# A change to a kernel

A Trainium2 kernel in Tile for eight cores. Each change is traced through the code before it is run; then its result is given, and at the end why.

## The inputs

From the reference program:

~~~python
kernel_name = 'mk_conv_seq_d1_conv_nchw512_3e84c6'
def setup_float32(seed: int = 0):
    np.random.seed(seed)
    _w = jnp.asarray
    def _rec_inputs():
        import jax
        import jax.numpy as jnp
        _gk = jax.random.key(0)
        x = -0.0001732 + 1 * jax.random.normal(jax.random.fold_in(_gk, 1), (4, 512, 48, 48), jnp.float32)
        return x
    x = _rec_inputs()
    def _L0_conv_setup():
        import math
        import jax, jax.numpy as jnp
        import numpy as np
        EPS = 1e-05
        NUM_GROUPS = 32
        def _group_norm(x, scale, bias):
            b, c, h, w = x.shape
            xr = x.reshape(b, NUM_GROUPS, c // NUM_GROUPS, h, w)
            mean = xr.mean(axis=(2, 3, 4), keepdims=True)
            var = xr.var(axis=(2, 3, 4), keepdims=True)
            xn = ((xr - mean) * jax.lax.rsqrt(var + EPS)).reshape(b, c, h, w)
            return xn * scale[None, :, None, None] + bias[None, :, None, None]
        key = jax.random.key(0)
        ks = jax.random.split(key, 4)
        B, C, H, W = (4, 512, 48, 48)
        return {'x': jax.random.normal(ks[0], (B, C, H, W), dtype=jnp.float32), 'gn_scale': jnp.ones((C,), dtype=jnp.float32), 'gn_bias': jnp.zeros((C,), dtype=jnp.float32), 'qkv_w': jax.random.normal(ks[1], (3 * C, C), dtype=jnp.float32) * (1.0 / math.sqrt(C)), 'qkv_b': jnp.zeros((3 * C,), dtype=jnp.float32), 'proj_w': jax.random.normal(ks[2], (C, C), dtype=jnp.float32) * (1.0 / math.sqrt(C)), 'proj_b': jnp.zeros((C,), dtype=jnp.float32), 'num_heads': 8}
    _L0_conv_all = _L0_conv_setup()
    _L0_conv_in = {k: v for k, v in _L0_conv_all.items() if k in ('gn_scale', 'gn_bias', 'qkv_w', 'qkv_b', 'proj_w', 'proj_b', )}
    del _L0_conv_all
    return {
        "x": x,
        "L0_conv_gn_scale": _L0_conv_in["gn_scale"],
        "L0_conv_gn_bias": _L0_conv_in["gn_bias"],
        "L0_conv_qkv_w": _L0_conv_in["qkv_w"],
        "L0_conv_qkv_b": _L0_conv_in["qkv_b"],
        "L0_conv_proj_w": _L0_conv_in["proj_w"],
        "L0_conv_proj_b": _L0_conv_in["proj_b"],
    }
def setup_inputs():
    return {k: jnp.asarray(v).astype(jnp.bfloat16) for k, v in setup_float32(0).items()}
~~~

## The kernel

This version passes the check below.

~~~python
import numpy as np
from concourse import mybir
import concourse.bass as bass
from concourse.libnrt import PhysicalAddress, get_dma_mask_from_physical, logical_to_physical_core_id
from concourse.masks import make_identity
BF = mybir.dt.bfloat16
F16 = mybir.dt.float16
F32 = mybir.dt.float32
I32 = mybir.dt.int32
ACT = mybir.ActivationFunctionType
ALU = mybir.AluOpType
ET = mybir.EngineType
AX = mybir.AxisListType
T = 1152
NT = T // 128
CHUNKS = [(0, 256), (256, 256), (512, 256), (768, 256), (1024, 128)]
VW = 65
KV = T + NT * 2 * VW
SCALE = float(np.float16(1.0 / np.sqrt(np.sqrt(64.0)))) ** 2
GROUP = [list(range(8))]
def input_shard_spec():
    return {"x": (("core_a", "core_b"), None, "hbm", None)}
def _phys(arm, rank):
    lg = arm.logical - arm.logical % 8 + rank
    return logical_to_physical_core_id(lg, arm.node_id_4 & 1, trn_type="TRN2")
def _route(arm, rank, engines=16):
    me, to = arm.pa.phys, _phys(arm, rank)
    free = get_dma_mask_from_physical(me, to)
    mine = [e for e in range(16) if free >> e & 1][:engines]
    pa = PhysicalAddress.from_phys(to)
    return dict(pid=pa.pnc, routing_id=pa.rid, dma_engine_mask=sum(1 << e for e in mine)), len(mine)
def kernel(tc, ins, outs):
    nc = tc.nc
    x_in = ins["x"][0].rearrange("(ct p) h w -> p ct (h w)", p=128)
    gsc, gbi = ins["L0_conv_gn_scale"], ins["L0_conv_gn_bias"]
    qkv_w, qkv_b = ins["L0_conv_qkv_w"], ins["L0_conv_qkv_b"]
    proj_w, proj_b = ins["L0_conv_proj_w"], ins["L0_conv_proj_b"]
    out = outs[0]
    import contextlib
    with contextlib.ExitStack() as es:
        P = lambda name, bufs: es.enter_context(tc.sbuf_pool(name=name, bufs=bufs))
        cst = P("cst", 1)
        wpool = P("wnat", 4)
        ppool = P("pexp", 9)
        npool = P("norm", 2)
        spool = P("small", 1)
        apool = P("aT", 3)
        S_ps = es.enter_context(tc.psum_pool(name="S", bufs=2))
        F_ps = es.enter_context(tc.psum_pool(name="F", bufs=1))
        A_ps = es.enter_context(tc.psum_pool(name="A", bufs=1))
        x_sb = cst.tile([128, 4, T], BF, name="x_sb")
        xn = cst.tile([128, 4, T], BF, name="xn")
        wT = [cst.tile([128, 4, 384], BF, name=f"wT{h}") for h in range(4)]
        pT = cst.tile([128, 4, 512], BF, name="pT")
        q_sb = [cst.tile([128, T], F16, name=f"q{h}") for h in range(4)]
        kv_own = [cst.tile([128, KV], F16, name=f"kvo{h}") for h in range(4)]
        kv_par = [cst.tile([128, KV], F16, name=f"kvp{h}") for h in range(4)]
        y_sb = [cst.tile([128, 4, w], BF, name=f"y{c}") for c, (_, w) in enumerate(CHUNKS)]
        recv = [cst.tile([128, 7, 4 * w], BF, name=f"recv{c}") for c, (_, w) in enumerate(CHUNKS)]
        stat = cst.tile([128, 8], F32, name="stat")
        stat_par = cst.tile([128, 8], F32, name="stat_par")
        ident = cst.tile([128, 128], BF, name="ident")
        G = cst.tile([128, 128], F32, name="G")
        vecs = cst.tile([128, 32], F32, name="vecs")
        vb = cst.tile([128, 512], BF, name="vb")
        rows = cst.tile([20, 128], BF, name="rows")
        colf = cst.tile([128, 20], F32, name="colf")
        cc = es.enter_context(tc.collective(
            replica_groups=GROUP, sems=10,
            shared_outs=[stat_par[:]] + [t[:] for t in kv_par] + [t[:] for t in recv]))
        sems = cc.sems
        w_view = qkv_w.rearrange("(s h p) c -> p h s c", s=3, h=4, p=128)
        pw_view = proj_w.rearrange("(o p) c -> p o c", p=128)
        for ct in range(4):
            nc.sync.dma_start(out=x_sb[:, ct, :], in_=x_in[:, ct, :])
        wn = [None] * 4
        def load_w(h):
            wn[h] = wpool.tile([128, 3, 512], BF, name=f"wn{h}", tag="wn")
            if h > 1:
                nc.gpsimd.tensor_copy(wn[h][:, 0, 0:1], stat_par[:, 0:1])
            nc.sync.dma_start(out=wn[h][:], in_=w_view[:, h])
        load_w(0)
        nc.sync.dma_start(out=rows[0:4, :], in_=gsc.rearrange("(c p) -> c p", p=128))
        nc.sync.dma_start(out=rows[4:8, :], in_=gbi.rearrange("(c p) -> c p", p=128))
        nc.sync.dma_start(out=rows[8:16, :], in_=qkv_b[0:1024].rearrange("(c p) -> c p", p=128))
        nc.sync.dma_start(out=rows[16:20, :], in_=proj_b.rearrange("(c p) -> c p", p=128))
        nc.sync.dma_start(out=vb[:], in_=qkv_b[1024:1536].rearrange("(o c) -> o c", o=1).broadcast_to([128, 512]))
        load_w(1)
        pwn = wpool.tile([128, 4, 512], BF, name="pwn", tag="pwn", bufs=1)
        one = spool.tile([128, 1], F32, name="one")
        nc.vector.memset(one[:], 1.0)
        seen = spool.tile([128, 2, 1], F32, name="seen")
        warm = spool.tile([128, 1], F32, name="warm")
        nc.scalar.activation(out=warm[:], in_=one[:], func=ACT.Sqrt)
        make_identity(nc, ident[:])
        nc.gpsimd.memset(G[:], 1.0 / 32.0)
        Gv = G[:].rearrange("p (g c) -> p g c", c=16)
        nc.gpsimd.affine_select(out=Gv, in_=Gv, compare_op=ALU.is_ge, fill=0.0, base=0,
                                pattern=[[-16, 8], [0, 16]], channel_multiplier=1)
        nc.gpsimd.affine_select(out=Gv, in_=Gv, compare_op=ALU.is_ge, fill=0.0, base=15,
                                pattern=[[16, 8], [0, 16]], channel_multiplier=-1)
        for h in range(4):
            ones = kv_own[h][:, T:].rearrange("p (j d) -> p j d", d=VW)[:, :, 64:65]
            nc.gpsimd.memset(ones, 1.0)
        bn = spool.tile([128, 4, 3, 6], F32, name="bn")
        mv = spool.tile([128, 4, 2], F32, name="mv")
        junk = spool.tile([128, T], BF, name="junk")
        acc = spool.tile([128, 2], F32, name="acc")
        sq = spool.tile([128, 4], F32, name="sq")
        st = stat[:].rearrange("p (c k) -> p c k", k=2)
        nc.scalar.activation(out=junk[:], in_=x_sb[:, 1, :], func=ACT.Identity, accum_out=acc[:, 0:1])
        nc.scalar.activation(out=junk[:], in_=x_sb[:, 1, :], func=ACT.Square, accum_out=acc[:, 1:2])
        for ct in (0, 2, 3):
            for c in range(3):
                nc.vector.bn_stats(out=bn[:, ct, c, :], in_=x_sb[:, ct, c * 384:(c + 1) * 384])
            nc.vector.bn_aggr(out=mv[:, ct, :], in_=bn[:, ct])
            nc.vector.scalar_tensor_tensor(out=st[:, ct, 1:2], in0=mv[:, ct, 0:1], scalar=mv[:, ct, 0:1],
                                           in1=mv[:, ct, 1:2], op0=ALU.mult, op1=ALU.add)
            nc.gpsimd.tensor_copy(st[:, ct, 0:1], mv[:, ct, 0:1])
        nc.gpsimd.tensor_scalar(out=st[:, 1, :], in0=acc[:], scalar1=1.0 / T, scalar2=0.0, op0=ALU.mult, op1=ALU.add)
        def send_pair(dst, src, sem):
            for arm in tc.SwitchCoreId([ET.Pool], n=128):
                r, n = _route(arm, arm.logical % 8 ^ 1)
                assert n == 16
                cc.remote_dma(dst, src, remote_sem=sem, **r)
            cc.wait_inc(sem, 16, acquire=[dst])
        send_pair(stat_par[:], stat[:], sems[0])
        load_w(2)
        load_w(3)
        nc.gpsimd.tensor_copy(pwn[:, 0, 0:1], stat_par[:, 0:1])
        nc.sync.dma_start(out=pwn[:], in_=pw_view)
        def slot(dt=F32, n=512, s=False):
            if s:
                return S_ps.tile([128, 2, n], dt, name="S", tag="S")
            return F_ps.tile([128, 2, n], dt, name="F", tag="F")
        def normalize(ct, lo, n, eng):
            o, i_ = xn[:, ct, lo:lo + n], x_sb[:, ct, lo:lo + n]
            if eng is nc.scalar:
                nc.scalar.activation(out=o, in_=i_, func=ACT.Identity, scale=ga[:, ct:ct + 1], bias=gb[:, ct:ct + 1])
            else:
                eng.tensor_scalar(out=o, in0=i_, scalar1=ga[:, ct:ct + 1], scalar2=gb[:, ct:ct + 1],
                                  op0=ALU.mult, op1=ALU.add)
        with tc.manual_schedule(engines={ET.PE, ET.Activation}):
            def w_transpose(h, s=False):
                ps = slot(BF, 1024, s)
                psf = ps[:].rearrange("p a b -> p (a b)")
                def piece(k):
                    for ct in range(4):
                        o = (k * 4 + ct) * 128
                        nc.tensor.transpose(psf[:, o:o + 128], wn[h][:, k, ct * 128:(ct + 1) * 128], ident[:])
                def drain(k, copy):
                    copy(wT[h][:, :, k * 128:(k + 1) * 128],
                         psf[:, k * 512:(k + 1) * 512].rearrange("p (c o) -> p c o", c=4))
                return piece, drain
            def w_fill(h):
                st = {}
                def first():
                    st["f"] = w_transpose(h)
                    st["f"][0](0)
                def last():
                    st["f"][0](2)
                    for k in range(3):
                        st["f"][1](k, nc.vector.tensor_copy)
                return [first, lambda: st["f"][0](1), last]
            def p_fill(half):
                st = {}
                def go(a):
                    ps = st["p"]
                    for o in range(4):
                        nc.tensor.transpose(ps[:, a, o * 128:(o + 1) * 128],
                                            pwn[:, o, (2 * half + a) * 128:(2 * half + a + 1) * 128], ident[:])
                def first():
                    st["p"] = slot(BF, 1024)
                    go(0)
                def last():
                    go(1)
                    nc.vector.tensor_copy(pT[:, 2 * half:2 * half + 2, :], st["p"][:, :, 0:512])
                return [first, last]
            cps = slot(BF, 1024, True)
            nc.tensor.transpose(cps[:, 0, 0:20], rows[:], ident[0:20, 0:20])
            nc.scalar.copy(colf[:], cps[:, 0, 0:20])
            gam, bet, bqk, pbf = colf[:, 0:4], colf[:, 4:8], colf[:, 8:16], colf[:, 16:20]
            tr, dr = w_transpose(0, True)
            for k in range(3):
                tr(k)
                dr(k, nc.scalar.copy)
            tr, dr = w_transpose(1, True)
            for k in range(3):
                tr(k)
                dr(k, nc.scalar.copy)
            def warm_up(n):
                for _ in range(n):
                    nc.tensor.matmul(wps[:, 0, 0:512], lhsT=ident[:], rhs=x_sb[:, 0, 0:512], start=True, stop=True)
            wps = slot()
            warm_up(2)
            gps = A_ps.tile([128, 512], F32, name="av0")
            nc.tensor.matmul(gps[:, 0:8], lhsT=G[:], rhs=stat[:], start=True, stop=False)
            nc.tensor.matmul(gps[:, 0:8], lhsT=G[:], rhs=stat_par[:], start=False, stop=True)
            warm_up(5)
            sm4 = lambda name: spool.tile([128, 4], F32, name=name)
            gm = spool.tile([128, 4, 2], F32, name="gm")
            nc.vector.tensor_copy(gm[:], gps[:, 0:8].rearrange("p (c k) -> p c k", k=2))
            msq, var, sd, rs, ga, mg, nb, gb = map(sm4, ["msq", "var", "sd", "rs", "ga", "mg", "nb", "gb"])
            nc.vector.tensor_tensor(out=msq[:], in0=gm[:, :, 0], in1=gm[:, :, 0], op=ALU.mult)
            nc.vector.tensor_tensor(out=var[:], in0=gm[:, :, 1], in1=msq[:], op=ALU.subtract)
            nc.vector.tensor_scalar(out=var[:], in0=var[:], scalar1=0.0, scalar2=1e-5, op0=ALU.max, op1=ALU.add)
            nc.scalar.activation(out=sd[:], in_=var[:], func=ACT.Sqrt)
            nc.scalar.activation(out=warm[:], in_=sd[:, 0:1], func=ACT.Exp, scale=-1.0)
            nc.vector.tensor_tensor(out=mg[:], in0=gm[:, :, 0], in1=gam, op=ALU.mult)
            nc.vector.reciprocal(out=rs[:], in_=sd[:])
            nc.vector.tensor_tensor(out=ga[:], in0=rs[:], in1=gam, op=ALU.mult)
            nc.vector.tensor_tensor(out=nb[:], in0=rs[:], in1=mg[:], op=ALU.mult)
            nc.vector.tensor_tensor(out=gb[:], in0=bet, in1=nb[:], op=ALU.subtract)
            for ct in range(4):
                normalize(ct, 0, 256, nc.scalar if ct == 3 else nc.vector)
            for ct in range(4):
                normalize(ct, 512, 640, nc.gpsimd)
            ROWS = [slice(0, 64), slice(64, 128)]
            def order(ps):
                nc.vector.tensor_copy(seen[:], ps[:, :, 0:1])
            def proj_fill(jobs, per, full=False, act="", s=False):
                st = {}
                ops = []
                for flip in range(1 if full else 2):
                    for ct in range(4):
                        for i in range(max(map(len, jobs))):
                            ops.append((ct, flip, i))
                def mm(ct, flip, i):
                    for r in range(2):
                        b = r ^ flip
                        if i >= len(jobs[b]):
                            continue
                        rw, (kind, h, a, n) = slice(0, 128) if full else ROWS[r], jobs[b][i]
                        o = sum(j[3] for j in jobs[b][:i])
                        dst = st["ps"][:, b, o:o + n]
                        if kind == "v":
                            e0 = 256 + (a % 128)
                            lhsT, rhs = xn[rw, ct, a // 128 * 128:a // 128 * 128 + 128], wT[h][rw, ct, e0:e0 + n]
                        else:
                            s0 = 0 if kind == "q" else 128
                            lhsT, rhs = wT[h][rw, ct, s0:s0 + 128], xn[rw, ct, a:a + n]
                        nc.tensor.matmul(dst, lhsT=lhsT, rhs=rhs, start=(ct == 0 and flip == 0 and i == 0),
                                         stop=(ct == 3 and (full or flip == 1)), skip_group_check=True)
                def drain(eng):
                    for b in range(2):
                        o = i = 0
                        while i < len(jobs[b]):
                            kind, h, a, n = jobs[b][i]
                            if kind == "v":
                                m = 1
                                while n == 128 and i + m < len(jobs[b]) and jobs[b][i + m][0] == "v":
                                    m += 1
                                j0, e0, ne = a // 128, a % 128 // 64, n // 64
                                dst = kv_own[h][:, T:].rearrange("p (j e d) -> p j e d", e=2, d=VW)
                                bias = vb[:, h * 128 + a % 128:h * 128 + a % 128 + n]
                                bias = bias.rearrange("p (o e d) -> p o e d", o=1, d=64).broadcast_to([128, m, ne, 64])
                                nc.vector.tensor_tensor(
                                    out=dst[:, j0:j0 + m, e0:e0 + ne, 0:64],
                                    in0=st["ps"][:, b, o:o + m * n].rearrange("p (j e d) -> p j e d", j=m, d=64),
                                    in1=bias, op=ALU.add)
                            else:
                                m = 1
                                si = 0 if kind == "q" else 1
                                dst, src = (q_sb, kv_own)[si][h][:, a:a + n], st["ps"][:, b, o:o + n]
                                bias = bqk[:, si * 4 + h:si * 4 + h + 1]
                                if kind in eng:
                                    nc.scalar.activation(out=dst, in_=src, func=ACT.Identity, bias=bias)
                                else:
                                    nc.vector.tensor_scalar(out=dst, in0=src, scalar1=bias, scalar2=None, op0=ALU.add)
                            o += m * n
                            i += m
                def piece(k):
                    def go():
                        if k == 0:
                            st["ps"] = slot(s=s)
                        for op in ops[k:k + per]:
                            if op == (0, 1, 0):
                                order(st["ps"])
                            mm(*op)
                        if k + per >= len(ops):
                            drain(act)
                    return go
                return [piece(k) for k in range(0, len(ops), per)]
            def run(fill):
                for p in fill:
                    p()
            q = lambda h, a, n: [("q", h, a, n)]
            k_ = lambda h, a, n: [("k", h, a, n)]
            v = lambda h, *js: [("v", h, j * 128, 128) for j in js]
            def send_kv(h):
                send_pair(kv_par[h][:], kv_own[h][:], sems[1 + h])
            units = [(h, c) for h in range(4) for c in range(3)] + [(h, c) for c in (3, 4) for h in range(4)]
            P_t, S_t, AV, aT, an_t = {}, {}, {}, {}, {}
            def steps_of(u):
                w = CHUNKS[units[u][1]][1]
                n = 512 // w
                return [(u, list(range(j, min(j + n, 18)))) for j in range(0, 18, n)]
            def kt(h, j):
                t = kv_own[h] if j < NT else kv_par[h]
                return t[:, j % NT * 128:(j % NT + 1) * 128]
            def vt(h, j):
                t = kv_own[h] if j < NT else kv_par[h]
                return t[:, T:].rearrange("p (j e d) -> p j e d", e=2, d=VW)[:, j % NT]
            def QK(st_):
                u, js = st_
                h, c = units[u]
                lo, w = CHUNKS[c]
                s_t = S_t[u, js[0]] = slot(s=True)
                for i, j in enumerate(js):
                    k = kt(h, j)
                    for e, rw in enumerate(ROWS):
                        nc.tensor.matmul(s_t[:, e, i * w:(i + 1) * w], lhsT=k[rw], rhs=q_sb[h][rw, lo:lo + w],
                                         start=True, stop=True, skip_group_check=True)
            def EXP(st_):
                u, js = st_
                n = len(js) * CHUNKS[units[u][1]][1]
                p = P_t[u, js[0]] = ppool.tile([128, 2, 512], BF, name="P")
                nc.scalar.activation(out=p[:, :, 0:n], in_=S_t.pop((u, js[0]))[:, :, 0:n], func=ACT.Exp, scale=SCALE)
            def AVM(st_):
                u, js = st_
                h, c = units[u]
                w = CHUNKS[c][1]
                nt = w // 128
                if js[0] == 0:
                    AV[u] = [A_ps.tile([128, 512], F32, name=f"av{r}") for r in range(2)]
                p = P_t.pop((u, js[0]))
                for i, j in enumerate(js):
                    v = vt(h, j)
                    for e in range(2):
                        for t in range(nt):
                            n = e * nt + t
                            o = i * w + t * 128
                            for r, rw in enumerate(ROWS):
                                nc.tensor.matmul(AV[u][r][:, n * VW:(n + 1) * VW], lhsT=p[rw, e, o:o + 128],
                                                 rhs=v[rw, e, :], start=(j == 0 and n == 0), stop=(j == 17),
                                                 skip_group_check=True)
                if js[-1] == 17:
                    norm(u)
            def norm(u):
                nt = CHUNKS[units[u][1]][1] // 128
                n = 2 * nt
                a0, a1 = AV.pop(u)
                tmp = npool.tile([128, 4 * VW], F32, name="tmp")
                nc.vector.tensor_copy(tmp[:, 0:n * VW], a1[:, 0:n * VW])
                sm = npool.tile([128, 4, VW], F32, name="sm")
                nc.vector.tensor_tensor(out=sm[:, 0:n].rearrange("p n d -> p (n d)"), in0=a0[:, 0:n * VW],
                                        in1=tmp[:, 0:n * VW], op=ALU.add)
                rec = npool.tile([128, 4, 1], F32, name="rec")
                nc.vector.reciprocal(out=rec[:, 0:n], in_=sm[:, 0:n, 64:65])
                an = an_t[u] = npool.tile([128, 2, 2, 64], BF, name="an", bufs=4)
                nc.vector.tensor_tensor(out=an[:, 0:nt].rearrange("p t e d -> p e t d"),
                                        in0=sm[:, 0:n, 0:64].rearrange("p (e t) d -> p e t d", e=2),
                                        in1=rec[:, 0:n].rearrange("p (e t) o -> p e t o", e=2).broadcast_to([128, 2, nt, 64]),
                                        op=ALU.mult)
            def a_fill(us):
                def go():
                    ps = slot(BF, 1024)
                    o = 0
                    for u in us:
                        h, c = units[u]
                        w = CHUNKS[c][1]
                        if c not in aT:
                            aT[c] = apool.tile([128, 4, 256], BF, name=f"aT{c % 3}", bufs=1)
                        an = an_t.pop(u)
                        for t in range(w // 128):
                            nc.tensor.transpose(ps[:, 0, o + t * 128:o + (t + 1) * 128],
                                                an[:, t].rearrange("p e d -> p (e d)"), ident[:])
                        o += w
                    o = 0
                    for u in us:
                        h, c = units[u]
                        w = CHUNKS[c][1]
                        nc.vector.tensor_copy(aT[c][:, h, 0:w], ps[:, 0, o:o + w])
                        o += w
                return [go]
            def o_fill(c, ocs, per, full=False):
                lo, w = CHUNKS[c]
                st = {}
                ops = [(h, flip, i) for flip in range(1 if full else 2) for h in range(4) for i in range(len(ocs) // 2)]
                def piece(k):
                    def go():
                        if k == 0:
                            st["ps"] = slot()
                        for h, flip, i in ops[k:k + per]:
                            if (h, flip, i) == (0, 1, 0):
                                order(st["ps"])
                            for r in range(2):
                                b, rw = r ^ flip, slice(0, 128) if full else ROWS[r]
                                oc = ocs[2 * i + b]
                                nc.tensor.matmul(st["ps"][:, b, i * w:(i + 1) * w], lhsT=pT[rw, h, oc * 128:(oc + 1) * 128],
                                                 rhs=aT[c][rw, h, 0:w], start=(h == 0 and flip == 0 and i == 0),
                                                 stop=(h == 3 and (full or flip == 1)), skip_group_check=True)
                        if k + per >= len(ops):
                            for i in range(len(ocs)):
                                nc.vector.scalar_tensor_tensor(
                                    out=y_sb[c][:, ocs[i], :], in0=st["ps"][:, i % 2, i // 2 * w:(i // 2 + 1) * w],
                                    scalar=pbf[:, ocs[i]:ocs[i] + 1], in1=x_sb[:, ocs[i], lo:lo + w],
                                    op0=ALU.add, op1=ALU.add)
                    return go
                return [piece(k) for k in range(0, len(ops), per)]
            def gather(c):
                lo, w = CHUNKS[c]
                sem = sems[5 + c]
                for arm in tc.SwitchCoreId([ET.Pool, ET.SP], n=512):
                    rank = arm.logical % 8
                    if rank == 0:
                        total = 0
                        for r in range(1, 8):
                            total += bin(get_dma_mask_from_physical(_phys(arm, r), arm.pa.phys)).count("1")
                        cc.wait_inc(sem, total, acquire=[recv[c][:]])
                        for r in range(8):
                            o = out[r // 2].rearrange("(oc p) h w -> p oc (h w)", p=128)
                            o = o[:, :, r % 2 * T + lo: r % 2 * T + lo + w]
                            src = y_sb[c][:] if r == 0 else recv[c][:, r - 1, :].rearrange("p (oc w) -> p oc w", oc=4)
                            nc.sync.dma_start(out=o, in_=src)
                    else:
                        rt, n = _route(arm, 0)
                        cc.remote_dma(recv[c][:, rank - 1, :], y_sb[c][:].rearrange("p o w -> p (o w)"),
                                      remote_sem=sem, **rt)
            allsteps = [steps_of(u) for u in range(len(units))]
            seq = [allsteps[u][i] for i in range(4) for u in range(2)]
            for u in range(2):
                seq += allsteps[u][4:]
            for u in range(2, len(units)):
                seq += allsteps[u]
            avseq = [s_ for u in range(len(units)) for s_ in allsteps[u]]
            pos = {(s_[0], s_[1][0]): i for i, s_ in enumerate(seq)}
            n = len(seq)
            last = {u: max(i for i, s_ in enumerate(seq) if s_[0] == u) for u in range(len(units))}
            queue = []
            def at(step, pieces):
                queue.append((step, pieces))
            at(0, proj_fill([k_(0, 512, 256), k_(0, 768, 256)], 8, True))
            at(0, proj_fill([v(0, 0, 1, 2, 3), v(0, 4, 5, 6, 7)], 8, True))
            at(0, proj_fill([k_(0, 1024, 128), [("v", 0, 1024, 128)]], 8, True))
            at(0, [lambda: send_kv(0)])
            at(0, proj_fill([q(0, 512, 256), []], 8, True))
            for h in range(1, 4):
                if h > 1:
                    at(0, w_fill(h))
                at(0, proj_fill([q(h, 0, 512), k_(h, 0, 512)], 2))
                at(0, proj_fill([v(h, 0, 1, 2, 3), v(h, 4, 5, 6, 7)], 8))
                if h > 1:
                    at(last[3 * h - 4] + 3, a_fill([3 * h - 6, 3 * h - 5, 3 * h - 4]))
                at(0, proj_fill([k_(h, 512, 512), q(h, 512, 512)], 2))
                at(0, proj_fill([k_(h, 1024, 128) + [("v", h, 1024, 64)], q(h, 1024, 128) + [("v", h, 1088, 64)]], 6))
                at(0, [lambda h=h: send_kv(h)])
            at(0, proj_fill([q(0, 768, 256), q(0, 1024, 128)], 2))
            at(0, p_fill(0))
            at(0, p_fill(1))
            at(last[8] + 3, a_fill([6, 7, 8]))
            for c in range(3):
                at(last[9 + c] + 3, a_fill([9 + c]))
                at(last[9 + c] + 4, o_fill(c, [0, 1, 2, 3], 3))
                at(0, [lambda c=c: gather(c)])
            at(last[13] + 3, a_fill([12, 13]))
            at(last[15] + 3, a_fill([14, 15]))
            at(0, o_fill(3, [0, 1, 2, 3], 3))
            at(0, [lambda: gather(3)])
            at(last[17] + 3, a_fill([16, 17]))
            at(last[18] + 3, a_fill([18]))
            state = {"i": 0, "p": 0, "t": 0}
            def pump(g):
                while state["i"] < len(queue):
                    t, pieces = queue[state["i"]]
                    if g < max(t, state["t"]):
                        return
                    pieces[state["p"]]()
                    state["p"] += 1
                    if state["p"] < len(pieces):
                        return
                    state.update(i=state["i"] + 1, p=0, t=g + (2 if g > 6 else 1))
                    return
            run(proj_fill([q(0, 0, 256), k_(0, 0, 256)], 8, True, act="q"))
            for ct in range(4):
                normalize(ct, 256, 256, nc.scalar if ct == 3 else nc.vector)
            run(proj_fill([q(0, 256, 256), k_(0, 256, 256)], 8, True, s=True))
            QK(seq[0])
            QK(seq[1])
            ai = 0
            for g in range(n):
                EXP(seq[g])
                if g + 2 < n:
                    QK(seq[g + 2])
                for _ in range(2 if g > 6 else 0):
                    if ai < n and pos[avseq[ai][0], avseq[ai][1][0]] <= g - (2 if avseq[ai][1][0] == 0 and ai else 1):
                        AVM(avseq[ai])
                        ai += 1
                pump(g)
            while ai < n:
                AVM(avseq[ai])
                ai += 1
            while state["i"] < len(queue):
                pump(10 ** 6 + 10 * state["i"])
            run(a_fill([19]))
            run(o_fill(4, [0, 1, 2, 3], 99, True))
            gather(4)
~~~

## The check

Each version is built for the chip and then run in the instruction-level simulator with its race detector on. The run must end, and the outputs must be finite and agree with the reference within bounds. A version can fail by a data race, a semaphore race, a deadlock, NaN or inf, wrong values, a read of memory that it has not written, or a refusal by the build. The simulator fills memory that was never written with NaN and refuses most reads of bytes that still belong to an earlier tile. Tile gives a tile its slot at its first write; tiles of one tag take their slots in the order in which the code first writes them, while other ready work may be reordered; a deadlock over slots is found when the kernel is built. The race detector takes semaphore waits and drains, with what follows from them, as order. Queue order serves between TensorE's matmuls and transposes, except in the row-tile case below; on another engine it does not order a compute instruction's write after an earlier compute instruction's read, whatever the distance. It also counts as data races, when nothing orders them, two engines on one PSUM bank and 32-partition quadrant, reads included; two matmuls from different row tiles of one tiling mode into one bank and quadrant; and two Pool instructions in which different Q7 cores both read or both write the same 16 partitions, the cores being counted from each operand's start partition. A wait on an engine's compute instruction covers its earlier compute instructions. Most reads of SBUF or PSUM bytes last written under another tensor's name are refused, padding included.

## Change 1, to the kernel above

~~~diff
--- before.py
+++ after.py
@@ -129,10 +129,11 @@
         load_w(3)
         nc.gpsimd.tensor_copy(pwn[:, 0, 0:1], stat_par[:, 0:1])
         nc.sync.dma_start(out=pwn[:], in_=pw_view)
-        def slot(dt=F32, n=512, s=False):
-            if s:
-                return S_ps.tile([128, 2, n], dt, name="S", tag="S")
-            return F_ps.tile([128, 2, n], dt, name="F", tag="F")
+        def bank_pair(dt=F32, n=512):
+            return [F_ps.tile([128, n], dt, name=f"F{b}", tag=f"F{b}")[:] for b in range(2)]
+        def s_pair(dt=F32, n=512):
+            t = S_ps.tile([128, 2, n], dt, name="S", tag="S")
+            return [t[:, b, :] for b in range(2)]
         def normalize(ct, lo, n, eng):
             o, i_ = xn[:, ct, lo:lo + n], x_sb[:, ct, lo:lo + n]
             if eng is nc.scalar:
@@ -141,57 +142,43 @@
                 eng.tensor_scalar(out=o, in0=i_, scalar1=ga[:, ct:ct + 1], scalar2=gb[:, ct:ct + 1],
                                   op0=ALU.mult, op1=ALU.add)
         with tc.manual_schedule(engines={ET.PE, ET.Activation}):
-            def w_transpose(h, s=False):
-                ps = slot(BF, 1024, s)
-                psf = ps[:].rearrange("p a b -> p (a b)")
-                def piece(k):
+            TR = 66.0
+            def w_fill(h, copies, pair=bank_pair):
+                st = {}
+                def tr(k):
+                    if k == 0:
+                        st["ps"] = pair(BF, 1024)
                     for ct in range(4):
-                        o = (k * 4 + ct) * 128
-                        nc.tensor.transpose(psf[:, o:o + 128], wn[h][:, k, ct * 128:(ct + 1) * 128], ident[:])
-                def drain(k, copy):
-                    copy(wT[h][:, :, k * 128:(k + 1) * 128],
-                         psf[:, k * 512:(k + 1) * 512].rearrange("p (c o) -> p c o", c=4))
-                return piece, drain
-            def w_fill(h):
+                        o = k % 2 * 512 + ct * 128
+                        nc.tensor.transpose(st["ps"][k // 2][:, o:o + 128], wn[h][:, k, ct * 128:(ct + 1) * 128], ident[:])
+                    if k == 2:
+                        for i, copy in enumerate(copies):
+                            copy(wT[h][:, :, i * 128:(i + 1) * 128],
+                                 st["ps"][i // 2][:, i % 2 * 512:i % 2 * 512 + 512].rearrange("p (c o) -> p c o", c=4))
+                return [(4 * TR + 200, lambda k=k: tr(k)) for k in range(3)]
+            def p_fill():
                 st = {}
-                def first():
-                    st["f"] = w_transpose(h)
-                    st["f"][0](0)
-                def last():
-                    st["f"][0](2)
-                    for k in range(3):
-                        st["f"][1](k, nc.vector.tensor_copy)
-                return [first, lambda: st["f"][0](1), last]
-            def p_fill(half):
-                st = {}
-                def go(a):
-                    ps = st["p"]
+                def tr(ct):
+                    if ct == 0:
+                        st["ps"] = bank_pair(BF, 1024)
                     for o in range(4):
-                        nc.tensor.transpose(ps[:, a, o * 128:(o + 1) * 128],
-                                            pwn[:, o, (2 * half + a) * 128:(2 * half + a + 1) * 128], ident[:])
-                def first():
-                    st["p"] = slot(BF, 1024)
-                    go(0)
-                def last():
-                    go(1)
-                    nc.vector.tensor_copy(pT[:, 2 * half:2 * half + 2, :], st["p"][:, :, 0:512])
-                return [first, last]
-            cps = slot(BF, 1024, True)
-            nc.tensor.transpose(cps[:, 0, 0:20], rows[:], ident[0:20, 0:20])
-            nc.scalar.copy(colf[:], cps[:, 0, 0:20])
+                        nc.tensor.transpose(st["ps"][ct // 2][:, (ct % 2 * 4 + o) * 128:(ct % 2 * 4 + o + 1) * 128],
+                                            pwn[:, o, ct * 128:(ct + 1) * 128], ident[:])
+                    if ct % 2:
+                        nc.vector.tensor_copy(pT[:, ct - 1:ct + 1, :].rearrange("p c o -> p (c o)"), st["ps"][ct // 2])
+                return [(4 * TR + 200, lambda ct=ct: tr(ct)) for ct in range(4)]
+            def run(fill):
+                for _, fn in fill:
+                    fn()
+            cps = s_pair(BF, 1024)[0]
+            nc.tensor.transpose(cps[:, 0:20], rows[:], ident[0:20, 0:20])
+            nc.scalar.copy(colf[:], cps[:, 0:20])
             gam, bet, bqk, pbf = colf[:, 0:4], colf[:, 4:8], colf[:, 8:16], colf[:, 16:20]
-            tr, dr = w_transpose(0, True)
-            for k in range(3):
-                tr(k)
-                dr(k, nc.scalar.copy)
-            tr, dr = w_transpose(1, True)
-            for k in range(3):
-                tr(k)
-                dr(k, nc.scalar.copy)
+            run(w_fill(0, [nc.scalar.copy] * 3, s_pair))
             def warm_up(n):
                 for _ in range(n):
-                    nc.tensor.matmul(wps[:, 0, 0:512], lhsT=ident[:], rhs=x_sb[:, 0, 0:512], start=True, stop=True)
-            wps = slot()
+                    nc.tensor.matmul(wps[0], lhsT=ident[:], rhs=x_sb[:, 0, 0:512], start=True, stop=True)
+            wps = bank_pair()
             warm_up(2)
             gps = A_ps.tile([128, 512], F32, name="av0")
             nc.tensor.matmul(gps[:, 0:8], lhsT=G[:], rhs=stat[:], start=True, stop=False)
@@ -217,8 +204,9 @@
                 normalize(ct, 512, 640, nc.gpsimd)
             ROWS = [slice(0, 64), slice(64, 128)]
             def order(ps):
-                nc.vector.tensor_copy(seen[:], ps[:, :, 0:1])
-            def proj_fill(jobs, per, full=False, act="", s=False):
+                nc.vector.tensor_copy(seen[:, 0, :], ps[0][:, 0:1])
+                nc.vector.tensor_copy(seen[:, 1, :], ps[1][:, 0:1])
+            def proj_fill(jobs, full=False, act="", pair=bank_pair):
                 st = {}
                 ops = []
                 for flip in range(1 if full else 2):
@@ -232,7 +220,7 @@
                             continue
                         rw, (kind, h, a, n) = slice(0, 128) if full else ROWS[r], jobs[b][i]
                         o = sum(j[3] for j in jobs[b][:i])
-                        dst = st["ps"][:, b, o:o + n]
+                        dst = st["ps"][b][:, o:o + n]
                         if kind == "v":
                             e0 = 256 + (a % 128)
                             lhsT, rhs = xn[rw, ct, a // 128 * 128:a // 128 * 128 + 128], wT[h][rw, ct, e0:e0 + n]
@@ -256,12 +244,12 @@
                                 bias = bias.rearrange("p (o e d) -> p o e d", o=1, d=64).broadcast_to([128, m, ne, 64])
                                 nc.vector.tensor_tensor(
                                     out=dst[:, j0:j0 + m, e0:e0 + ne, 0:64],
-                                    in0=st["ps"][:, b, o:o + m * n].rearrange("p (j e d) -> p j e d", j=m, d=64),
+                                    in0=st["ps"][b][:, o:o + m * n].rearrange("p (j e d) -> p j e d", j=m, d=64),
                                     in1=bias, op=ALU.add)
                             else:
                                 m = 1
                                 si = 0 if kind == "q" else 1
-                                dst, src = (q_sb, kv_own)[si][h][:, a:a + n], st["ps"][:, b, o:o + n]
+                                dst, src = (q_sb, kv_own)[si][h][:, a:a + n], st["ps"][b][:, o:o + n]
                                 bias = bqk[:, si * 4 + h:si * 4 + h + 1]
                                 if kind in eng:
                                     nc.scalar.activation(out=dst, in_=src, func=ACT.Identity, bias=bias)
@@ -269,21 +257,18 @@
                                     nc.vector.tensor_scalar(out=dst, in0=src, scalar1=bias, scalar2=None, op0=ALU.add)
                             o += m * n
                             i += m
-                def piece(k):
-                    def go():
-                        if k == 0:
-                            st["ps"] = slot(s=s)
-                        for op in ops[k:k + per]:
-                            if op == (0, 1, 0):
-                                order(st["ps"])
-                            mm(*op)
-                        if k + per >= len(ops):
-                            drain(act)
-                    return go
-                return [piece(k) for k in range(0, len(ops), per)]
-            def run(fill):
-                for p in fill:
-                    p()
+                def step(k):
+                    if k == 0:
+                        st["ps"] = pair()
+                    mm(*ops[k])
+                    if not full and 2 * (k + 1) == len(ops):
+                        order(st["ps"])
+                    if k + 1 == len(ops):
+                        drain(act)
+                def cost(op):
+                    ns = [j[op[2]][3] for j in jobs if op[2] < len(j)]
+                    return (sum(ns) if full else max(ns)) * 0.52
+                return [(cost(ops[k]), lambda k=k: step(k)) for k in range(len(ops))]
             q = lambda h, a, n: [("q", h, a, n)]
             k_ = lambda h, a, n: [("k", h, a, n)]
             v = lambda h, *js: [("v", h, j * 128, 128) for j in js]
@@ -305,7 +290,7 @@
                 u, js = st_
                 h, c = units[u]
                 lo, w = CHUNKS[c]
-                s_t = S_t[u, js[0]] = slot(s=True)
+                s_t = S_t[u, js[0]] = S_ps.tile([128, 2, 512], F32, name="S", tag="S")
                 for i, j in enumerate(js):
                     k = kt(h, j)
                     for e, rw in enumerate(ROWS):
@@ -354,7 +339,7 @@
                                         op=ALU.mult)
             def a_fill(us):
                 def go():
-                    ps = slot(BF, 1024)
+                    ps = F_ps.tile([128, 1024], BF, name="F0", tag="F0")
                     o = 0
                     for u in us:
                         h, c = units[u]
@@ -363,41 +348,39 @@
                             aT[c] = apool.tile([128, 4, 256], BF, name=f"aT{c % 3}", bufs=1)
                         an = an_t.pop(u)
                         for t in range(w // 128):
-                            nc.tensor.transpose(ps[:, 0, o + t * 128:o + (t + 1) * 128],
+                            nc.tensor.transpose(ps[:, o + t * 128:o + (t + 1) * 128],
                                                 an[:, t].rearrange("p e d -> p (e d)"), ident[:])
                         o += w
                     o = 0
                     for u in us:
                         h, c = units[u]
                         w = CHUNKS[c][1]
-                        nc.vector.tensor_copy(aT[c][:, h, 0:w], ps[:, 0, o:o + w])
+                        nc.vector.tensor_copy(aT[c][:, h, 0:w], ps[:, o:o + w])
                         o += w
-                return [go]
-            def o_fill(c, ocs, per, full=False):
+                return [(200 + TR * sum(CHUNKS[units[u][1]][1] // 128 for u in us), go)]
+            def o_fill(c, ocs, full=False):
                 lo, w = CHUNKS[c]
                 st = {}
                 ops = [(h, flip, i) for flip in range(1 if full else 2) for h in range(4) for i in range(len(ocs) // 2)]
-                def piece(k):
-                    def go():
-                        if k == 0:
-                            st["ps"] = slot()
-                        for h, flip, i in ops[k:k + per]:
-                            if (h, flip, i) == (0, 1, 0):
-                                order(st["ps"])
-                            for r in range(2):
-                                b, rw = r ^ flip, slice(0, 128) if full else ROWS[r]
-                                oc = ocs[2 * i + b]
-                                nc.tensor.matmul(st["ps"][:, b, i * w:(i + 1) * w], lhsT=pT[rw, h, oc * 128:(oc + 1) * 128],
-                                                 rhs=aT[c][rw, h, 0:w], start=(h == 0 and flip == 0 and i == 0),
-                                                 stop=(h == 3 and (full or flip == 1)), skip_group_check=True)
-                        if k + per >= len(ops):
-                            for i in range(len(ocs)):
-                                nc.vector.scalar_tensor_tensor(
-                                    out=y_sb[c][:, ocs[i], :], in0=st["ps"][:, i % 2, i // 2 * w:(i // 2 + 1) * w],
-                                    scalar=pbf[:, ocs[i]:ocs[i] + 1], in1=x_sb[:, ocs[i], lo:lo + w],
-                                    op0=ALU.add, op1=ALU.add)
-                    return go
-                return [piece(k) for k in range(0, len(ops), per)]
+                def step(k):
+                    h, flip, i = ops[k]
+                    if k == 0:
+                        st["ps"] = bank_pair()
+                    for r in range(2):
+                        b, rw = r ^ flip, slice(0, 128) if full else ROWS[r]
+                        oc = ocs[2 * i + b]
+                        nc.tensor.matmul(st["ps"][b][:, i * w:(i + 1) * w], lhsT=pT[rw, h, oc * 128:(oc + 1) * 128],
+                                         rhs=aT[c][rw, h, 0:w], start=(h == 0 and flip == 0 and i == 0),
+                                         stop=(h == 3 and (full or flip == 1)), skip_group_check=True)
+                    if not full and 2 * (k + 1) == len(ops):
+                        order(st["ps"])
+                    if k + 1 == len(ops):
+                        for i in range(len(ocs)):
+                            nc.vector.scalar_tensor_tensor(
+                                out=y_sb[c][:, ocs[i], :], in0=st["ps"][i % 2][:, i // 2 * w:(i // 2 + 1) * w],
+                                scalar=pbf[:, ocs[i]:ocs[i] + 1], in1=x_sb[:, ocs[i], lo:lo + w],
+                                op0=ALU.add, op1=ALU.add)
+                return [(w * 0.52, lambda k=k: step(k)) for k in range(len(ops))]
             def gather(c):
                 lo, w = CHUNKS[c]
                 sem = sems[5 + c]
@@ -430,51 +413,53 @@
             queue = []
             def at(step, pieces):
                 queue.append((step, pieces))
-            at(0, proj_fill([k_(0, 512, 256), k_(0, 768, 256)], 8, True))
-            at(0, proj_fill([v(0, 0, 1, 2, 3), v(0, 4, 5, 6, 7)], 8, True))
-            at(0, proj_fill([k_(0, 1024, 128), [("v", 0, 1024, 128)]], 8, True))
-            at(0, [lambda: send_kv(0)])
-            at(0, proj_fill([q(0, 512, 256), []], 8, True))
+            call = lambda fn, *a: [(0, lambda: fn(*a))]
+            at(0, proj_fill([k_(0, 512, 256), k_(0, 768, 256)], True))
+            at(0, proj_fill([v(0, 0, 1, 2, 3), v(0, 4, 5, 6, 7)], True))
+            at(0, proj_fill([k_(0, 1024, 128), [("v", 0, 1024, 128)]], True))
+            at(0, call(send_kv, 0))
+            at(0, proj_fill([q(0, 512, 256), []], True))
             for h in range(1, 4):
-                if h > 1:
-                    at(0, w_fill(h))
-                at(0, proj_fill([q(h, 0, 512), k_(h, 0, 512)], 2))
-                at(0, proj_fill([v(h, 0, 1, 2, 3), v(h, 4, 5, 6, 7)], 8))
+                at(0, w_fill(h, [nc.vector.tensor_copy] * 3))
+                at(0, proj_fill([q(h, 0, 512), k_(h, 0, 512)]))
+                at(0, proj_fill([v(h, 0, 1, 2, 3), v(h, 4, 5, 6, 7)]))
                 if h > 1:
                     at(last[3 * h - 4] + 3, a_fill([3 * h - 6, 3 * h - 5, 3 * h - 4]))
-                at(0, proj_fill([k_(h, 512, 512), q(h, 512, 512)], 2))
-                at(0, proj_fill([k_(h, 1024, 128) + [("v", h, 1024, 64)], q(h, 1024, 128) + [("v", h, 1088, 64)]], 6))
-                at(0, [lambda h=h: send_kv(h)])
-            at(0, proj_fill([q(0, 768, 256), q(0, 1024, 128)], 2))
-            at(0, p_fill(0))
-            at(0, p_fill(1))
+                at(0, proj_fill([k_(h, 512, 512), q(h, 512, 512)]))
+                at(0, proj_fill([k_(h, 1024, 128) + [("v", h, 1024, 64)], q(h, 1024, 128) + [("v", h, 1088, 64)]]))
+                at(0, call(send_kv, h))
+            at(0, proj_fill([q(0, 768, 256), q(0, 1024, 128)], True))
+            at(0, p_fill())
             at(last[8] + 3, a_fill([6, 7, 8]))
             for c in range(3):
                 at(last[9 + c] + 3, a_fill([9 + c]))
-                at(last[9 + c] + 4, o_fill(c, [0, 1, 2, 3], 3))
-                at(0, [lambda c=c: gather(c)])
+                at(0, o_fill(c, [0, 1, 2, 3]))
+                at(0, call(gather, c))
             at(last[13] + 3, a_fill([12, 13]))
-            at(last[15] + 3, a_fill([14, 15]))
-            at(0, o_fill(3, [0, 1, 2, 3], 3))
-            at(0, [lambda: gather(3)])
+            at(last[15] + 2, a_fill([14, 15]))
+            at(0, o_fill(3, [0, 1, 2, 3]))
+            at(0, call(gather, 3))
             at(last[17] + 3, a_fill([16, 17]))
-            at(last[18] + 3, a_fill([18]))
-            state = {"i": 0, "p": 0, "t": 0}
-            def pump(g):
+            at(last[18] + 2, a_fill([18]))
+            state = {"i": 0, "p": 0, "t": 0, "credit": 0.0}
+            def pump(g, budget):
+                state["credit"] = min(state["credit"] + budget, 450.0)
                 while state["i"] < len(queue):
-                    t, pieces = queue[state["i"]]
-                    if g < max(t, state["t"]):
+                    t, ops = queue[state["i"]]
+                    cost, fn = ops[state["p"]]
+                    if cost and (g < max(t, state["t"]) or state["credit"] <= 0):
                         return
-                    pieces[state["p"]]()
+                    fn()
+                    state["credit"] -= cost
                     state["p"] += 1
-                    if state["p"] < len(pieces):
-                        return
-                    state.update(i=state["i"] + 1, p=0, t=g + (2 if g > 6 else 1))
-                    return
-            run(proj_fill([q(0, 0, 256), k_(0, 0, 256)], 8, True, act="q"))
+                    if state["p"] == len(ops):
+                        state.update(i=state["i"] + 1, p=0)
+                        if cost:
+                            state["t"] = g + (2 if g > 6 else 1)
+            run(proj_fill([q(0, 0, 256), k_(0, 0, 256)], True, act="q"))
             for ct in range(4):
                 normalize(ct, 256, 256, nc.scalar if ct == 3 else nc.vector)
-            run(proj_fill([q(0, 256, 256), k_(0, 256, 256)], 8, True, s=True))
+            run(proj_fill([q(0, 256, 256), k_(0, 256, 256)], True, pair=s_pair))
             QK(seq[0])
             QK(seq[1])
             ai = 0
@@ -482,16 +467,18 @@
                 EXP(seq[g])
                 if g + 2 < n:
                     QK(seq[g + 2])
+                budget = 1100.0 if g < 8 else 620.0
                 for _ in range(2 if g > 6 else 0):
                     if ai < n and pos[avseq[ai][0], avseq[ai][1][0]] <= g - (2 if avseq[ai][1][0] == 0 and ai else 1):
                         AVM(avseq[ai])
                         ai += 1
-                pump(g)
+                        budget -= 264.0
+                pump(g, budget)
             while ai < n:
                 AVM(avseq[ai])
                 ai += 1
             while state["i"] < len(queue):
-                pump(10 ** 6 + 10 * state["i"])
+                pump(10 ** 6 + 10 * state["i"], 10 ** 6)
             run(a_fill([19]))
-            run(o_fill(4, [0, 1, 2, 3], 99, True))
+            run(o_fill(4, [0, 1, 2, 3], True))
             gather(4)
~~~

### Trace

1. Hunks, in order.
- `slot` becomes `bank_pair` (two one-bank tiles, tags F0 and F1) and `s_pair` (one two-bank S tile, two views).
- `w_transpose`, `w_fill` and `p_fill` become lists of `(cost, fn)`. Weight block 1 is no longer transposed up front.
- `order` does two copies, one per bank.
- `proj_fill`, `a_fill` and `o_fill` are cut into single operations with costs.
- `QK` takes its S tile directly.
- The queue is rebuilt, and `w_fill(1)` now goes through it.
- `pump(g, budget)` spends a credit that is capped at 450.
- The main loop passes 1100 while g < 8, then 620, less 264 per AVM.

2. PSUM space. An S tile is 2 × 512 × 4 = 4096 bytes, two banks, with 2 bufs: 4 banks. F0 and F1 take one each and av0 and av1 one each, for 8 of 8. A bf16 tile of 1024 is 2048 bytes, one bank. The space fits.

3. `w_fill` indices. For k = 0, 1, 2 the bank is `k // 2` = 0, 0, 1 and the offset `k % 2 * 512` = 0, 512, 0. The copies read the same places by i. Each piece is four 128-column transposes with even runs, so the paired 2-byte writes land in their own words. The indices agree.

4. Row tiles. With half rows, flip 0 sends row tile r to bank r, and flip 1 sends it to bank r^1. Could two row tiles meet in one bank? `if not full and 2 * (k + 1) == len(ops): order(st["ps"])` comes after the last flip-0 operation, since flip is the outermost loop of `ops`. Each copy reads one bank. The flip-1 matmul into that bank must follow the copy, which itself follows the flip-0 writes there. For `o_fill`, len(ops) = 2·4·2 = 16 and the copy comes after k = 7. The separation that the Trainium skill requires between row tiles writing one bank and quadrant is present.

5. Tiles without a writer. `proj_fill([q(0, 512, 256), []], True)` and `wps` leave F1 untouched. Nobody reads these F1 tiles: `drain` walks zero jobs for b = 1. No bad read arises there. How the builder treats an unused tile is not in the printed lines.

6. The new pump decides when each projection is emitted relative to the QK that reads it. In the loop the order is `EXP(seq[g])`, `QK(seq[g + 2])`, AVM, then `pump(g, budget)`. First the deadlines. `seq` starts with four interleaved steps of units 0 and 1, positions 0 to 7. Position 8 is `allsteps[0][4]`, and width 256 gives two j per step, so it covers j = 8 and 9. With NT = 9, j = 8 reads `kv_own[0][:, 1024:1152]` and j = 9 reads `kv_par[0][:, 0:128]`. That QK is emitted at g = 6, before `pump(6)`. Position 4 (j = 4, 5) is emitted at g = 2 and position 6 (j = 6, 7) at g = 4.

7. Running the pump by hand. The credit starts at 0.
- g = 0: `min(0 + 1100, 450.0)` = 450. The first job holds k 512–767 and k 768–1023, full rows, four operations of (256 + 256)·0.52 = 266.24. The credit goes 183.76, then −82.48. Stop after two operations.
- g = 1: the credit is 450 again. Two operations finish the job and its drain is emitted; t = 1 + 1 = 2.

The k reads at g = 2 and g = 4 therefore follow their writes.

8. The second job is V tiles 0–3 and 4–7. It has 4 ct × 4 i = 16 operations of (128 + 128)·0.52 = 133.12. From 450 the credit falls to 316.88, 183.76, 50.64 and −82.48: four operations per pump. Pumps 2, 3, 4 and 5 do them all, and t = 6.

9. The third job is `k_(0, 1024, 128)` with V tile 8, four operations of 133.12. It can start only at g = 6, runs its four there, and drains into `kv_own[0][:, 1024:1152]`. `send_kv(0)` has cost 0 and follows in the same `pump(6)`.

10. Could the 1100 budget rescue this? The cap is applied before spending, so each pump has at most 450 to spend. Could the job start at g = 5? `state["t"]` is set to g + 1 = 6 at the V job's end, and the credit is negative there too. Neither lets it in.

11. So `QK(seq[8])` at g = 6 is emitted ahead of both writers. Has anything written those bytes earlier? In `kv_own[0]` the Pool memset fills only column 64 of each V block, past column T. The start-up fills write k 0–511 and the first queued job k 512–1023. Columns 1024–1151 have no writer. `kv_par[0]` is written only by the partner's remote DMA, whose `cc.wait_inc(..., acquire=[dst])` is also inside `pump(6)`.

12. Might the scheduler move the writer ahead? Dependencies follow the traced order: the later drain becomes a write after this read, and PE is inside `manual_schedule`, so the matmul keeps its place. The j = 8 read cannot get the projected keys on any schedule. The j = 9 read has no wait before it, so a partner write would also be unordered with it; that race depends on arrival, while the unwritten own-key read does not.

13. Other deadlines, briefly. AVM of step 0 needs V tiles 0 and 1, drained in pump 5, and AVM starts only at g = 7. The `q(0, 512, 256)` job comes from pump 7 on, before g = 16. These add nothing earlier.

14. Weighing. PSUM space, transposes and row-tile order hold. The pump's cap delays the last own key tile and the pair exchange by one step past their first QK. Forecast: PE reads never-written key columns for j = 8. This is certain on every schedule and is met before NaN could reach an output; the unordered read of `kv_par[0]` ranks behind it as only possible, and NaN in the scores would be the same fault under another name.

Verdict before the run: it reads memory that it has not written, or goes out of bounds (chance of passing: 4 in 100).

### Result

The version read memory that it had not written, or went out of bounds.

~~~text
concourse.bass_interp.WorkerFailure: Worker process crashed during simulation: 1 (exit code 1), 2 (exit code 1), 3 (exit code 1), 4 (exit code 1), 5 (exit code 1), 6 (exit code 1), 7 (exit code 1), 8 (exit code 1)
Worker 1 raised RuntimeError: Attempt to read data for sbuf tensor kvo0_132 (id: 17) accessed memory that's uninitialized
(The other workers' errors are in this exception's `raised`, and on stderr.)
~~~

## Trying a fix

Steps 9 to 11 found it: `kvo0_132` is `kv_own[0]`, whose columns 1024 to 1151 `QK(seq[8])` reads at g = 6 before `pump(6)` emits their drain. Credit and `state["t"]` know no deadline, so later heads' projections can slip equally; a due step per job cures all.

~~~diff
--- before.py
+++ after.py
@@ -412,24 +412,26 @@
             last = {u: max(i for i, s_ in enumerate(seq) if s_[0] == u) for u in range(len(units))}
             queue = []
-            def at(step, pieces):
-                queue.append((step, pieces))
+            def at(step, pieces, due=float("inf")):
+                queue.append((step, pieces, due))
             call = lambda fn, *a: [(0, lambda: fn(*a))]
-            at(0, proj_fill([k_(0, 512, 256), k_(0, 768, 256)], True))
-            at(0, proj_fill([v(0, 0, 1, 2, 3), v(0, 4, 5, 6, 7)], True))
-            at(0, proj_fill([k_(0, 1024, 128), [("v", 0, 1024, 128)]], True))
+            at(0, proj_fill([k_(0, 512, 256), k_(0, 768, 256)], True), pos[0, 4] - 3)
+            at(0, proj_fill([v(0, 0, 1, 2, 3), v(0, 4, 5, 6, 7)], True), pos[0, 8] - 3)
+            at(0, proj_fill([k_(0, 1024, 128), [("v", 0, 1024, 128)]], True), pos[0, 8] - 3)
             at(0, call(send_kv, 0))
-            at(0, proj_fill([q(0, 512, 256), []], True))
+            at(0, proj_fill([q(0, 512, 256), []], True), pos[2, 0] - 3)
             for h in range(1, 4):
-                at(0, w_fill(h, [nc.vector.tensor_copy] * 3))
-                at(0, proj_fill([q(h, 0, 512), k_(h, 0, 512)]))
-                at(0, proj_fill([v(h, 0, 1, 2, 3), v(h, 4, 5, 6, 7)]))
+                first = last[3 * h - 2] if h > 1 else pos[3, 0] - 3
+                at(0, w_fill(h, [nc.vector.tensor_copy] * 3), first)
+                at(0, proj_fill([q(h, 0, 512), k_(h, 0, 512)]), first)
+                at(0, proj_fill([v(h, 0, 1, 2, 3), v(h, 4, 5, 6, 7)]), first)
                 if h > 1:
-                    at(last[3 * h - 4] + 3, a_fill([3 * h - 6, 3 * h - 5, 3 * h - 4]))
-                at(0, proj_fill([k_(h, 512, 512), q(h, 512, 512)]))
-                at(0, proj_fill([k_(h, 1024, 128) + [("v", h, 1024, 64)], q(h, 1024, 128) + [("v", h, 1088, 64)]]))
+                    at(last[3 * h - 4] + 3, a_fill([3 * h - 6, 3 * h - 5, 3 * h - 4]), first)
+                at(0, proj_fill([k_(h, 512, 512), q(h, 512, 512)]), pos[3 * h, 4] - 3)
+                at(0, proj_fill([k_(h, 1024, 128) + [("v", h, 1024, 64)], q(h, 1024, 128) + [("v", h, 1088, 64)]]),
+                   pos[3 * h, 8] - 3)
                 at(0, call(send_kv, h))
-            at(0, proj_fill([q(0, 768, 256), q(0, 1024, 128)], True))
-            at(0, p_fill())
-            at(last[8] + 3, a_fill([6, 7, 8]))
+            at(0, proj_fill([q(0, 768, 256), q(0, 1024, 128)], True), last[10])
+            at(0, p_fill(), last[10])
+            at(last[8] + 3, a_fill([6, 7, 8]), last[10])
             for c in range(3):
                 at(last[9 + c] + 3, a_fill([9 + c]))
@@ -446,7 +448,7 @@
                 state["credit"] = min(state["credit"] + budget, 450.0)
                 while state["i"] < len(queue):
-                    t, ops = queue[state["i"]]
+                    t, ops, due = queue[state["i"]]
                     cost, fn = ops[state["p"]]
-                    if cost and (g < max(t, state["t"]) or state["credit"] <= 0):
+                    if cost and g < due and (g < max(t, state["t"]) or state["credit"] <= 0):
                         return
                     fn()
~~~

`pump(5)` now finishes V, forces the last key tile and then runs `send_kv(0)`, before QK at g = 6. Heads 1 to 3 finish by pumps 28, 55 and 82, one step before their j = 8 reads. `a_fill` is forced by 44, 71 and 98, before `an` needs a fifth slot. No memory is added. Remaining risks are an untested pacing race or slot order after the first fault, judged modest. Chance of passing: 85 in 100.

The patched version passed the check.

The run confirms the cured order on the simulator, though the patched version was not run on a chip. At a due step a job ignores credit and the pause after the previous job, so the change's even pacing is given up there. The dues on heads 1 to 3 and on `a_fill` were not tested alone. The `a_fill` entries from `a_fill([9])` on carry no due and rest on natural pacing.

## Why change 1 failed

The deciding rule is from the code: a tile's write must be traced before its read. In the earlier passing kernel the same `QK` was protected by pieces of eight operations: the key tile was issued in pump 3 and the send in pump 4. A chip would be harmed too: those matmuls would multiply leftover bytes instead of the projected keys (not run).

The trace in hindsight. Steps 6 to 11 decided it. Recounting gives the same 266.24 and 133.12 per operation, and the same −82.48 at the end of each of the pumps 0 to 6.

Step 14 is loose: "by one step past their first QK" is false, since the drain and the send come in the same trip, g = 6, just after the read.

The result settles the missing own-key writer of steps 11 and 12. The unordered `kv_par[0]` read of step 12 was not reported; the patched version does not have it, as `send_kv(0)` is issued in pump 5. Step 1 is wrong on one point: `a_fill` was not cut into single operations; it stays one entry with all its transposes and copies, and now carries a cost. Step 5 left the unused F1 tile to the builder, and the passing run shows that it is accepted. Step 13 counted only head 0; deadlines of later heads were not traced, and the failing run stopped before reaching them.

To carry over. When a change paces queued work by a credit or a cap, run the pump by hand against the first consumer of each queued result, including whether the consumer is issued before the pump in the same loop trip.
